# A change to a kernel

A Trainium2 kernel in raw Bass. Each change is traced through the code before it is run; then its result is given, and at the end why.

## The inputs

The reference program's inputs, by name, type and shape:

~~~text
x: float32 [4, 512, 256]
cond_1024: float32 [4, 256]
L0_cond_adaln_mamba_w: float32 [256, 768]
L0_cond_adaln_mamba_b: float32 [768]
L0_cond_adaln_mlp_w: float32 [256, 768]
L0_cond_adaln_mlp_b: float32 [768]
L0_cond_mlp_w1: float32 [256, 512]
L0_cond_mlp_w2: float32 [256, 512]
L0_cond_mlp_w3: float32 [512, 256]
L0_cond_fwd_in_w: float32 [256, 1024]
L0_cond_fwd_xproj_w: float32 [512, 640]
L0_cond_fwd_dt_bias: float32 [512]
L0_cond_fwd_A_log: float32 [512, 64]
L0_cond_fwd_D: float32 [512]
L0_cond_fwd_out_w: float32 [512, 256]
L0_cond_bwd_in_w: float32 [256, 1024]
L0_cond_bwd_xproj_w: float32 [512, 640]
L0_cond_bwd_dt_bias: float32 [512]
L0_cond_bwd_A_log: float32 [512, 64]
L0_cond_bwd_D: float32 [512]
L0_cond_bwd_out_w: float32 [512, 256]
L1_cond_mat_qkv_w: float32 [768, 256]
L1_cond_q_bias: float32 [256]
L1_cond_v_bias: float32 [256]
L1_cond_scale_mul: float32 [1, 16, 1, 1]
L1_cond_proj_w: float32 [256, 256]
L1_cond_proj_b: float32 [256]
L1_cond_ada_w: float32 [1536, 256]
L1_cond_ada_b: float32 [1536]
L1_cond_fc1_w: float32 [1024, 256]
L1_cond_fc1_b: float32 [1024]
L1_cond_fc2_w: float32 [256, 1024]
L1_cond_fc2_b: float32 [256]
~~~

## The kernel

This version passes the check below. Parts that the changes do not touch are left out, as marked.

~~~python
from contextlib import ExitStack
import concourse.bass as bass
from concourse import mybir
F32 = mybir.dt.float32
BF16 = mybir.dt.bfloat16
ALU = mybir.AluOpType
ACT = mybir.ActivationFunctionType
AX = mybir.AxisListType
P = 128
B = 4
L = 512
D = 256
DI = 512
NS = 64
HID = 512
FF = 1024
H = 16
HD = D // H
TT = L // P
KD = D // P
KI = DI // P
KH = HID // P
KF = FF // P
LANE = 32
HG = P // LANE
NG = H // HG
# ... lines 27 to 33 stand in the diff
PERIODS = UNITS // HG
S_PERIODS = (UNITS - LEAD) // S_STEP
Q_MAX_PERIOD = {HG * g - 2: g for g in range(1, NG)}
LANES_PERIOD = {HG * (g + 1) + 1: g for g in range(NG - 1)}
# ... lines 38 to 42 left out
HALF = ROWS // 2
SLOTS = 2
# ... lines 45 to 51 stand in the diff
DT_CAP = 30.0
IN_AT = (0, 1, 2, 4, 5, 6, 8, 9, 10, 12, 13, 14, 16, 17, 18, 20)
# ... lines 54 to 73 left out
EPS_MAMBA = 1e-5
EPS_LN = 1e-6
EPS_NORM = 1e-12
MAX_SCALE_MUL = 4.605170185988092
SHIFT, SCALE = 0, 1
GATE_MAMBA, GATE_MLP, GAMMA1, GAMMA2 = range(4)
Q_BIAS, V_BIAS, PROJ_B, FC2_B = range(4)
# ... lines 81 to 103 left out
def build(nc, inp, out):
    ctx = ExitStack()
    with ctx:
        def sb(name, shape, dtype=F32):
            return ctx.enter_context(nc.sbuf_tensor(name, shape, dtype))
        def sem(name):
            return ctx.enter_context(nc.semaphore(name))
        ident = sb("ident", [P, P])
# ... lines 112 to 114 left out
        mod = sb("mod", [P, 4, 2, KD, B])
        gate = sb("gate", [P, 4, D])
# ... lines 117 to 120 left out
        fc2_w = xproj_w[:].rearrange("p k n -> p (k n)")[:, 0:KF * D].rearrange("p (k d) -> p k d", d=D)
# ... lines 122 to 128 left out
        out_w = sb("out_w", [P, 2, KI, D])
        w3 = sb("w3", [P, KH, D])
        qkv_w = sb("qkv_w", [P, KD, 3 * D])
# ... lines 132 to 138 stand in the diff
        x_ahead = sb("x_ahead", [P, TT, D])
        stats = sb("stats", [P, TT, 6])
        mean_var = sb("mean_var", [P, TT, 2])
        var_eps = sb("var_eps", [P, TT])
        std = sb("std", [P, TT])
        rstd = sb("rstd", [P, TT])
        x_norm = sb("x_norm", [P, TT, D])
# ... lines 146 to 151 left out
        x_ssm, x_mlp = [part[:, 2 * i:2 * i + 2, :].rearrange("p r l -> p (r l)").rearrange("p (t d) -> p t d", d=D) for i in range(2)]
        x_att = x_ssm
# ... lines 154 to 165 left out
        y_chan = states[:, :, :].rearrange("p (a k) l -> p a k l", a=2)
# ... lines 167 to 172 left out
        gated = x_norm
        after_inflow = inflow_tok[:].rearrange("p a t c -> p (a t) c")
        qk = after_inflow[:, 0:TT, :]
        h_t = after_inflow[:, TT:TT + KD, :]
        qk_sq = state[:, :, :]
        v_ones = silu_z[:, 1, :, :].rearrange("p k (h e) -> p k h e", e=LANE)
        qk_pad = decay[:, :, :].rearrange("p r l -> p (r l)").rearrange("p (t g c) -> p t g c", t=TT, g=2 * NG)
        norm_sq = sb("norm_sq", [P, TT, 2 * H])
        norm = norm_sq
        norm_max = norm_sq
        norm_inv = sb("norm_inv", [P, TT, 2 * H])
        q_t = dt[:, 1, :, :]
        k_t = dtx_tok[:, 1, :, :]
        probs_t = [y_gated[:, i // KI, i % KI, :] for i in range(2 * KI)] + [states[:, KI + i, :] for i in range(KI)]
        o_lanes = c_rows[:].rearrange("p a j l -> p (a j) l")
# ... lines 188 to 194 stand in the diff
        banks = [ctx.enter_context(nc.psum_tensor(f"bank{i}", [P, 512], F32))[:] for i in range(8)]
        guest = banks[GUEST_BANK:GUEST_BANK + 2]
# ... lines 197 to 207 left out
        in_loaded = sem("in_loaded")
        out_stored = sem("out_stored")
# ... lines 210 to 215 stand in the diff
        a_exp_done = sem("a_exp_done")
        a_ready = sem("a_ready")
        cap_ready = sem("cap_ready")
        q_scale_ready = sem("q_scale_ready")
# ... lines 220 to 224 left out
        ln_stat = sem("ln_stat")
        ln_aggr = sem("ln_aggr")
        ln_var = sem("ln_var")
        ln_std = sem("ln_std")
        ln_rstd = sem("ln_rstd")
        ln_norm = sem("ln_norm")
        ln_turned = sem("ln_turned")
        ln_ready = sem("ln_ready")
        half_ready = sem("half_ready")
        ahead_stat = sem("ahead_stat")
        ahead_aggr = sem("ahead_aggr")
        ahead_var = sem("ahead_var")
        ahead_power = sem("ahead_power")
# ... lines 238 to 265 left out
        y_ready = sem("y_ready")
        y_turned = sem("y_turned")
# ... lines 268 to 291 stand in the diff
        q_max_ready = sem("q_max_ready")
        scores_t_mm = sem("scores_t_mm")
# ... lines 294 to 307 left out
        home = dict(cond=cond[:], mod_w=mod_w, mod_b=mod_b[:], gate_w=gate_w, gate_b=gate_b, dt_b=dt_b[:], a_log=a_log[:],
                    d_skip=d_skip[:], out_w=out_w[:], w3=w3[:], qkv_w=qkv_w[:], row_b=row_b[:], scale_mul=scale_mul[:],
                    proj_w=proj_w[:], fc1_b=fc1_b[:])
        ROW_INPUTS = ("gate_b", "row_b", "scale_mul")
        def load(eng, name, signal):
            src = inp[name].partition_broadcast(P) if name in ROW_INPUTS else inp[name]
            if name == "scale_mul":
                src = inp[name][0, :].partition_broadcast(P)
            eng.dma_start(home[name], src).then_inc(signal, 16)
        RES = 4
        x_of = [x_in, x_ssm, x_mlp, x_att, x_out]
# ... lines 319 to 335 left out
        def _(sp):
# ... lines 337 to 375 left out
            def batch(b, last):
                for r in range(0, BATCH_ROWS, HALF):
# ... lines 378 to 390 left out
                    if at == 24 and (d == 0 or not last):
                        sp.wait_ge(in_mm, (b * 2 + d + 2) * 2 * KI)
                    if at in (24, 26):
                        if d == 0 and not last:
                            load_in(0, (at - 24) // HALF)
                        elif (d == 0) == last:
                            load_fc1((at - 24) // HALF)
                    if at == 54 and (d == 0 or not last):
                        sp.wait_ge(b_tok_mm, b * 2 + d + 2)
# ... lines 400 to 403 left out
                sp.wait_ge(mlp_mm, (b + 1) * 2 * KH)
                sp.dma_start(fc2_w, inp["fc2_w"]).then_inc(fc2_loaded, 16)
                if not last:
                    sp.wait_ge(lanes_turned, (b + 1) * NG)
# ... lines 408 to 417 stand in the diff
            sp.wait_ge(out_stored, 16 * (B + 1))
        @block.gpsimd
        def _(pool):
            pool.memset(ident[:], 0.0).then_inc(ident_zero, 1)
            pool.wait_ge(ident_zero, 1)
            pool.affine_select(out=ident[:], in_=ident[:], compare_op=ALU.not_equal, fill=1.0, base=0,
                               pattern=[[-1, P]], channel_multiplier=1).then_inc(ident_ready, 1)
            pool.wait_ge(ident_ready, 1)
            pool.wait_ge(ssm_loaded, 16 * len(SSM))
            for d in range(2):
# ... lines 428 to 433 stand in the diff
            def prepare(n, d, s):
                if s in DTX_AT:
                    k = DTX_AT.index(s)
                    pool.wait_ge(dt_ready, n * KI + k + 1)
                    pool.tensor_tensor(dtx[:, k, :], dt[:, d, k, :], xs[:, k, :], ALU.mult).then_inc(dtx_ready, 1)
            def look_ahead(b, s):
                if s == AHEAD_POWER_AT:
                    pool.wait_ge(ahead_var, b + 1)
                    pool.tensor_tensor(rstd[:], var_eps[:], minus_half[:].to_broadcast([P, TT]), ALU.pow).then_inc(ahead_power, 1)
# ... lines 443 to 454 left out
            def batch(b, last):
# ... lines 456 to 463 left out
                pool.memset(qk_pad[:], 0.0).then_inc(pads_zero, 1)
                pool.wait_ge(pads_zero, b + 1)
                key_lanes = qk_pad[:, :, NG:2 * NG, :].rearrange("p t g (h e) -> p t (g h) e", e=LANE)
# ... lines 467 to 473 stand in the diff
        @block.scalar
        def _(act):
            act.wait_ge(first_loaded, 16 * len(FIRST))
            act.activation(silu_cond[:], cond[:], ACT.Silu).then_inc(cond_ready, 1)
# ... lines 478 to 491 stand in the diff
            def prepare(n, d, s):
# ... lines 493 to 500 left out
                if s in DT_EXP_AT:
# ... lines 502 to 505 left out
                    act.activation(part[:, k, :], part[:, k, :], ACT.Exp).then_inc(dt_exp, 1)
# ... lines 507 to 519 left out
            def look_ahead(b, s):
                if s == AHEAD_SHIFT_AT[1]:
                    act.wait_ge(ahead_turned, (b + 1) * KD)
                    act.activation(h_ssm[:, 1, :], guest[0], ACT.Identity, bias=mod[:, 0, SHIFT, 1, b:b + 1],
                                   scale=mod[:, 0, SCALE, 1, b:b + 1]).then_inc(h_high_ready, 1)
            def feed_scan(b, r):
# ... lines 526 to 535 left out
                act.activation(b_diag[:, r % SLOTS, :], ident[:], ACT.Copy,
                               scale=b_tok[:, d, TT - 1, s:s + 1]).then_inc(inflow_tok_ready, 1)
                for k in range(KI):
                    act.wait_ge(scanned, (row - SLOTS) * KI + k + 1 + TILE_CREDIT)
                    act.activation(decay[:, r % SLOTS * KI + k, :], dt[:, d, k, :], ACT.Exp,
                                   scale=a_neg[:, d, k, s:s + 1]).then_inc(decay_ready, 1)
# ... lines 542 to 546 left out
            def batch(b, last):
# ... lines 548 to 556 left out
                for k in range(KI):
                    act.wait_ge(y_turned, b * 2 * KI + k + 1)
                    act.activation(y_chan[:, 0, k, :], banks[k], ACT.Copy).then_inc(y_chan_act, 1)
                for k in range(KI // 2):
                    act.wait_ge(y_turned, b * 2 * KI + KI + k + 1)
                    act.activation(y_chan[:, 1, k, :], banks[KI + k], ACT.Copy).then_inc(y_chan_act, 1)
                ln(b, 1)
                for m in range(KH):
# ... lines 565 to 576 stand in the diff
                act.wait_ge(q_max_turned, b * NG + 1)
                act.activation(q_t[:, 0, :], banks[7], ACT.Copy).then_inc(q_max_ready, 1)
                for v in range(UNITS):
                    g, at = v // STEPS, v % STEPS
                    act.wait_ge(scores_t_mm, b * UNITS + v + 1)
                    if v >= len(probs_t):
                        act.wait_ge(pv_mm, b * NG * TT + (v - len(probs_t)) // HG + 1)
                    act.activation(probs_t[v % len(probs_t)], banks[S_BANKS + v % T_BANKS], ACT.Exp,
                                   scale=-1.0).then_inc(probs_t_ready, 1)
# ... lines 586 to 589 left out
                act.activation(o_t[:, 1, :], banks[1], ACT.Copy).then_inc(o_t_ready, 1)
# ... lines 591 to 597 left out
        def _(pe):
# ... lines 599 to 612 left out
            for b in range(B):
                for g in range(4):
# ... lines 615 to 618 left out
                    for kc in range(KD):
                        last = pe.matmul(banks[1 + u % 4][:, 0:D], c[:, kc, b:b + 1].to_broadcast([P, P]),
# ... lines 621 to 623 left out
            pe.wait_ge(mod_ready, 2)
# ... lines 625 to 638 stand in the diff
                    m, kc = at // KD, at % KD
# ... lines 640 to 647 left out
                    elif kc == 0:
                        pe.wait_ge(in_ready, n * 2 * KI + m - 1)
                    if m < KI:
                        lhs, rhs = in_w[:, kc, m * P:(m + 1) * P], h_ssm[:, kc, :]
                    else:
                        lhs, rhs = h_ssm[:, kc, (m - KI) * P:(m - KI + 1) * P], in_w[:, kc, DI:2 * DI]
# ... lines 654 to 717 left out
            def turn_inflow(b, r, k):
# ... lines 719 to 723 left out
                to = banks[k % INFLOW_BANKS]
# ... lines 725 to 743 left out
            def scan_row(b, r, last):
                d, s = r // NS, r % NS
                for k in range(KI):
# ... lines 747 to 756 left out
                    elif back >= 0:
                        sum_up(b, back // KI, back % KI)
                    if k == 1:
                        if d == 0 or not last:
# ... lines 761 to 779 stand in the diff
                    sum_up(b, back // KI, back % KI)
                pe.wait_ge(dtx_tok_ready, (b * 2 + (2 if last else 3)) * KI)
                for d in range(2):
                    if d == 1:
                        pe.wait_ge(y_ready, (b * 2 + 2) * TT)
                    for k in range(KI):
                        for t in range(TT):
# ... lines 787 to 804 stand in the diff
                for m in range(KH):
                    for w in range(2):
                        for kc in range(KD):
                            last = pe.matmul(banks[m + w * KH], w12[:, w, kc, m * P:(m + 1) * P], h_t[:, kc, :],
# ... lines 809 to 831 stand in the diff
                        return
                    owner = x - S_BANKS
                    for k, p in enumerate(TURN_PERIODS):
                        if turn_slot(p) == owner:
                            if p in Q_MAX_PERIOD:
                                pe.wait_ge(q_max_ready, b * NG + Q_MAX_PERIOD[p] + 1)
                            else:
                                pe.wait_ge(o_ready, b * NG + LANES_PERIOD[p] + 1)
# ... lines 840 to 843 left out
                def scores(u):
                    t, g, i = u % STEPS // HG, u // STEPS, u % HG
                    if u >= LEAD:
# ... lines 847 to 852 stand in the diff
                def turn_q_max(g, to):
                    pe.wait_ge(neg_ready, b * UNITS + (g + 1) * STEPS)
                    for t in range(TT):
                        last = pe.transpose(to[:, t * P:(t + 1) * P], qk_pad[:, t, g, :], ident[:])
                    last.then_inc(q_max_turned, 1)
                def scores_t(v):
# ... lines 859 to 866 stand in the diff
                    pe.matmul(banks[S_BANKS + v % T_BANKS], k_t[a, g, kt * P:(kt + 1) * P], q_t[a, g, :], start=True,
                              stop=True).then_inc(scores_t_mm, 1)
                def weigh(j):
                    g, kt = j // TT, j % TT
                    pe.wait_ge(probs_t_ready, b * UNITS + (j + 1) * HG)
                    if g and kt == 0:
                        pe.wait_ge(lanes_ready, b * NG + g)
                    for v in range(j * HG, (j + 1) * HG):
                        i = t_head(v)
                        last = pe.matmul(banks[7][i * LANE:(i + 1) * LANE, :], v_ones[:, kt, g * HG + i, :],
                                         probs_t[v % len(probs_t)], start=(kt == 0),
                                         stop=(kt == TT - 1), tile_position=(0, i * LANE))
                    last.then_inc(pv_mm, 1)
                def turn_lanes(g, to):
                    pe.wait_ge(lanes_ready, b * NG + g + 1)
                    for t in range(TT):
                        last = pe.transpose(to[:, t * P:(t + 1) * P], o_lanes[:, g, t * P:(t + 1) * P], ident[:])
# ... lines 884 to 890 stand in the diff
                    if j < S_PERIODS:
# ... lines 892 to 911 left out
                turn_lanes(NG - 1, turn_bank(PERIODS))
                pe.wait_ge(o_ready, (b + 1) * NG)
                for t in range(TT):
                    for f in range(KD):
# ... lines 916 to 922 stand in the diff
                    for kc in range(KD):
                        last = pe.matmul(banks[m], fc1_w[:, kc, m * P:(m + 1) * P], h_t[:, kc, :],
                                         start=(kc == 0), stop=(kc == KD - 1))
# ... lines 926 to 932 stand in the diff
        def _(dve):
            dve.wait_ge(first_loaded, 16 * len(FIRST))
            dve.wait_ge(mod_mm, 1)
            dve.tensor_tensor(mod[:].rearrange("p i w f b -> p (i w f) b"),
                              banks[0][:, 0:16 * B].rearrange("p (g b) -> p g b", b=B),
                              mod_b[:].rearrange("p i w f -> p (i w f)").unsqueeze(2).to_broadcast([P, 16, B]),
                              ALU.add).then_inc(mod_sum, 1)
            dve.wait_ge(mod_sum, 1)
            one_plus = mod[:, :, SCALE, :, :].rearrange("p i f b -> p i (f b)")
            dve.tensor_scalar(one_plus, one_plus, 1.0, None, ALU.add).then_inc(mod_ready, 1)
            dve.wait_ge(mod_ready, 1)
            ssm_mod = mod[:, 0, :, :, :].rearrange("p w f b -> p (w f b)")
            dve.tensor_scalar(ssm_mod, ssm_mod, 0.5, None, ALU.mult).then_inc(mod_ready, 1)
            for b in range(B):
                for g in range(4):
                    u = b * 4 + g
                    dve.wait_ge(gate_mm, u + 1)
                    dve.tensor_tensor(gate_all[:, b, g, :], banks[1 + u % 4][:, 0:D], gate_b[:, g, :],
                                      ALU.add).then_inc(gate_ready, 1)
            dve.wait_ge(a_exp_done, 1)
            dve.tensor_scalar(a_neg[:], a_exp[:], -1.0, None, ALU.mult).then_inc(a_ready, 1)
            dve.wait_ge(rest_loaded, 16 * len(REST))
            dve.tensor_scalar(scale_cap[:], scale_mul[:], MAX_SCALE_MUL, None, ALU.min).then_inc(cap_ready, 1)
# ... lines 956 to 1007 stand in the diff
                    dve.wait_ge(tanh_ready, n * 2 * KI + m + 1)
                    to = xs[:, m, :] if m < KI else silu_z[:, d, m - KI, :]
                    dve.scalar_tensor_tensor(to, part[:, m % KI, :], 1.0, guest[m % 2], ALU.add, ALU.mult).then_inc(in_ready, 1)
# ... lines 1011 to 1013 left out
                if s in DT_CAP_AT:
                    k = DT_CAP_AT.index(s)
                    dve.wait_ge(dt_mm, n * KI + k + 1)
                    dve.tensor_scalar(part[:, k, :], guest[(k + 1) % 2], dt_b[:, d, k:k + 1], DT_CAP,
                                      ALU.add, ALU.min).then_inc(dt_capped, 1)
                if s in DT_READY_AT:
                    k = DT_READY_AT.index(s)
                    dve.wait_ge(dt_log, n * KI + k + 1)
                    dve.scalar_tensor_tensor(dt[:, d, k, :], guest[(k + 1) % 2], dt_b[:, d, k:k + 1], part[:, k, :],
                                             ALU.add, ALU.max).then_inc(dt_ready, 1)
# ... lines 1024 to 1065 left out
            def batch(b, last):
# ... lines 1067 to 1081 left out
                dve.wait_ge(x_loaded, (b + 1) * 16)
                dve.wait_ge(gate_loaded, (b + 1) * 16)
# ... lines 1084 to 1133 stand in the diff
                    lane = i * LANE + HD
                    dve.tensor_reduce(qk_pad[:, t, g, lane:lane + 1], score_bank(u), AX.X,
                                      ALU.min).then_inc(neg_ready, 1)
                def divide(g, at):
                    o = at.rearrange("p (t i e) -> p t i e", t=TT, e=LANE)
                    dve.wait_ge(lanes_turned, b * NG + g + 1)
                    dve.reciprocal(sum_inv[:, g % 2, :, :], o[:, :, :, HD]).then_inc(sum_inv_ready, 1)
                    dve.wait_ge(sum_inv_ready, b * NG + g + 1)
                    dve.tensor_tensor(o_rows[:, :, g * HG * HD:(g + 1) * HG * HD].rearrange("p t (i e) -> p t i e", e=HD),
                                      o[:, :, :, 0:HD], sum_inv[:, g % 2, :, :].unsqueeze(3).to_broadcast([P, TT, HG, HD]),
                                      ALU.mult).then_inc(o_ready, 1)
                for u in range(LEAD):
                    least(u)
                for j in range(PERIODS):
# ... lines 1148 to 1150 left out
                    if j in Q_MAX_PERIOD:
                        g = Q_MAX_PERIOD[j]
                        dve.wait_ge(q_max_turned, b * NG + g + 1)
                        dve.tensor_copy(q_t[:, g, :], turn_bank(j)).then_inc(q_max_ready, 1)
                    if j in LANES_PERIOD:
                        divide(LANES_PERIOD[j], turn_bank(j))
# ... lines 1157 to 1165 stand in the diff
    import numpy as np
    import concourse.bacc as bacc
# ... lines 1168 to 1215 left out
~~~

## The check

Each version is built for the chip and then run in the instruction-level simulator with its race detector on. The run must end, and the outputs must be finite and agree with the reference within bounds. A version can fail by a data race, a semaphore race, a deadlock, NaN or inf, wrong values, a read of memory that it has not written, or a refusal by the build. The simulator fills memory that was never written with NaN and refuses most reads of bytes that still belong to an earlier tile. The race detector takes semaphore waits and drains, with what follows from them, as order. Queue order serves between TensorE's matmuls and transposes, except in the row-tile case below; on another engine it does not order a compute instruction's write after an earlier compute instruction's read, whatever the distance. It also counts as data races, when nothing orders them, two engines on one PSUM bank and 32-partition quadrant, reads included; two matmuls from different row tiles of one tiling mode into one bank and quadrant; and two Pool instructions in which different Q7 cores both read or both write the same 16 partitions, the cores being counted from each operand's start partition. A wait on an engine's compute instruction covers its earlier compute instructions. Most reads of SBUF or PSUM bytes last written under another tensor's name are refused, padding included.

## Change 1, to the kernel above

~~~diff
--- before.py
+++ after.py
@@ -27,7 +27,7 @@
 STEPS = TT * NG
 UNITS = TT * H
 LEAD = 31
-LEAD_BANKS = 7
+LEAD_BANKS = 6
 S_BANKS = 3
 T_BANKS = HG
 S_STEP = 3
@@ -45,7 +45,10 @@
 BATCH_ROWS = 2 * NS
 TILE_CREDIT = SLOTS * KI
 WEIGH_CREDIT = HALF * PAIRS + 1
-RES_CREDIT = 4
+LN_BANK = 6
+QK_BANK = 4
+TURN_BANK = 6
+LATE_TURN_AT = {1: 1, 4: 2, 7: 3}
 INFLOW_BANKS = 2
 GUEST_BANK = 2
 SUM_LAG = KI + 2
@@ -132,7 +135,7 @@
         row_b = sb("row_b", [P, 4, D])
         scale_mul = sb("scale_mul", [P, H])
         scale_cap = sb("scale_cap", [P, H])
-        q_scale = sb("q_scale", [P, H])
+        qk_scale = sb("qk_scale", [P, 2 * H])
         proj_w = sb("proj_w", [P, KD, D])
         fc1_b = sb("fc1_b", [P, KF])
         x_in = sb("x_in", [P, TT, D])
@@ -188,7 +191,6 @@
         sum_inv = sb("sum_inv", [P, 2, TT, HG])
         o_rows = state[:, 0:2, :].rearrange("p r l -> p (r l)").rearrange("p (t d) -> p t d", d=D)
         o_t = state[:, 2:2 + KD, :]
-        biased = dt[:, 1, 0:2, :].rearrange("p r l -> p (r l)").rearrange("p (t d) -> p t d", d=D)
         silu_a = state
         ab = after_inflow[:, 0:KH, :]
         gelu_h = y_gated[:, :, :, :].rearrange("p a k l -> p (a k) l")
@@ -210,6 +212,7 @@
         ident_zero = sem("ident_zero")
         ident_ready = sem("ident_ready")
         ones_ready = sem("ones_ready")
+        sign_ready = sem("sign_ready")
         pads_ready = sem("pads_ready")
         diag_ready = sem("diag_ready")
         cond_ready = sem("cond_ready")
@@ -268,24 +271,25 @@
         y_chan_act = sem("y_chan_act")
         y_chan_dve = sem("y_chan_dve")
         res_mm = sem("res_mm")
-        res_biased = sem("res_biased")
         res_gated = sem("res_gated")
         res_ready = sem("res_ready")
         mlp_mm = sem("mlp_mm")
         mlp_silu = sem("mlp_silu")
         mlp_ready = sem("mlp_ready")
         qkv_mm = sem("qkv_mm")
-        qk_ready = sem("qk_ready")
+        q_ready = sem("q_ready")
+        k_ready = sem("k_ready")
         v_ready = sem("v_ready")
         sq_ready = sem("sq_ready")
         norm_sq_ready = sem("norm_sq_ready")
         norm_ready = sem("norm_ready")
         norm_max_ready = sem("norm_max_ready")
         norm_inv_ready = sem("norm_inv_ready")
-        q_inv_ready = sem("q_inv_ready")
+        qk_inv_ready = sem("qk_inv_ready")
         qk_unit = sem("qk_unit")
         qk_turned = sem("qk_turned")
         qk_t_ready = sem("qk_t_ready")
+        q_t_first = sem("q_t_first")
         scores_mm = sem("scores_mm")
         neg_ready = sem("neg_ready")
         q_max_turned = sem("q_max_turned")
@@ -408,10 +412,10 @@
                     sp.wait_ge(fc1_mm, (b + 1) * KF)
                     for kc in range(KD):
                         load_in(1, kc)
-                    sp.wait_ge(res_mm, (b + 1) * RES * 2)
+                    sp.wait_ge(res_mm, (b + 1) * RES * TT)
                     for kc in range(KI):
                         load_xproj(1, kc)
-                sp.wait_ge(res_ready, (b * RES + RES) * 2)
+                sp.wait_ge(res_ready, (b + 1) * RES * TT)
                 sp.dma_start(out_rows[b], x_out[:]).then_inc(out_stored, 16)
             for b in range(B):
                 batch(b, b == B - 1)
@@ -428,6 +432,7 @@
                 for k in range(KI):
                     pool.tensor_scalar(d_diag[:, d, k, :], ident[:], d_skip[:, d, k:k + 1], None,
                                        ALU.mult).then_inc(diag_ready, 1)
+            pool.memset(qk_scale[:, H:2 * H], -1.0).then_inc(sign_ready, 1)
             pool.memset(minus_half[:], -0.5).then_inc(half_ready, 1)
             pool.wait_ge(half_ready, 1)
             pool.sem_inc(weighed, WEIGH_CREDIT)
@@ -467,7 +472,8 @@
                 pool.memset(key_lanes[:, :, :, HD:HD + 1], -1.0).then_inc(pads_ready, 1)
                 pool.memset(v_ones, 1.0).then_inc(ones_ready, 1)
                 for t in range(TT):
-                    pool.wait_ge(qk_ready, b * TT + t + 1)
+                    pool.wait_ge(q_ready, b * TT + t + 1)
+                    pool.wait_ge(k_ready, b * TT + t + 1)
                     pool.tensor_tensor(qk_sq[:, t, :], qk[:, t, :], qk[:, t, :], ALU.mult).then_inc(sq_ready, 1)
             for b in range(B):
                 batch(b, b == B - 1)
@@ -478,14 +484,20 @@
             act.wait_ge(ssm_loaded, 16 * len(SSM))
             act.activation(a_exp[:], a_log[:], ACT.Exp).then_inc(a_exp_done, 1)
             act.wait_ge(cap_ready, 1)
-            act.activation(q_scale[:], scale_cap[:], ACT.Exp).then_inc(q_scale_ready, 1)
+            act.activation(qk_scale[:, 0:H], scale_cap[:], ACT.Exp).then_inc(q_scale_ready, 1)
             def ln(b, i):
-                n = b * 3 + i - 1
-                act.wait_ge(ln_var, n + 1)
-                act.activation(std[:], var_eps[:], ACT.Sqrt).then_inc(ln_std, 1)
-                act.wait_ge(ln_turned, n + 1)
-                act.activation(h_t[:, 1, :], banks[1], ACT.Identity, bias=mod[:, i, SHIFT, 1, b:b + 1],
-                               scale=mod[:, i, SCALE, 1, b:b + 1]).then_inc(ln_ready, 1)
+                n = (b * 3 + i - 1) * TT
+                def shift(t):
+                    act.wait_ge(ln_turned, n + t + 1)
+                    for f in range(KD):
+                        act.activation(h_t[:, f, t * P:(t + 1) * P], banks[LN_BANK + t % 2][:, f * P:(f + 1) * P], ACT.Identity,
+                                       bias=mod[:, i, SHIFT, f, b:b + 1], scale=mod[:, i, SCALE, f, b:b + 1]).then_inc(ln_ready, 1)
+                for t in range(TT):
+                    act.wait_ge(ln_var, n + t + 1)
+                    act.activation(std[:, t:t + 1], var_eps[:, t:t + 1], ACT.Sqrt).then_inc(ln_std, 1)
+                    if t:
+                        shift(t - 1)
+                shift(TT - 1)
             act.wait_ge(mod_ready, 2)
             act.wait_ge(gate_ready, 4 * B)
             act.wait_ge(a_ready, 1)
@@ -565,12 +577,20 @@
                     act.wait_ge(mlp_mm, (b * KH + m) * 2 + 1)
                     act.activation(silu_a[:, m, :], banks[m], ACT.Silu).then_inc(mlp_silu, 1)
                 ln(b, 2)
-                act.wait_ge(norm_sq_ready, (b + 1) * TT)
-                act.activation(norm[:], norm_sq[:], ACT.Sqrt).then_inc(norm_ready, 1)
-                for i in range(0, 2 * NG, 2):
+                def root(t):
+                    act.wait_ge(norm_sq_ready, b * TT + t + 1)
+                    act.activation(norm[:, t, :], norm_sq[:, t, :], ACT.Sqrt).then_inc(norm_ready, 1)
+                for t in range(TT):
+                    act.wait_ge(q_ready, b * TT + t + 1)
+                    act.activation(qk[:, t, D:2 * D], banks[QK_BANK + t % 2][:, D:2 * D], ACT.Copy).then_inc(k_ready, 1)
+                    if t:
+                        root(t - 1)
+                root(TT - 1)
+                for i in range(1, 2 * NG):
+                    g = i // 2
                     act.wait_ge(qk_turned, b * 2 * NG + i + 1)
-                    to = q_t[:, i, :] if i < NG else k_t[:, i - NG, :]
-                    act.activation(to, banks[i], ACT.Copy).then_inc(qk_t_ready, 1)
+                    to = k_t[:, g, :] if i % 2 else q_t[:, g, :]
+                    act.activation(to, banks[TURN_BANK + i % 2], ACT.Copy).then_inc(qk_t_ready, 1)
                 def lanes(g):
                     act.wait_ge(pv_mm, (b * NG + g + 1) * TT)
                     act.activation(o_lanes[:, g, :], banks[7], ACT.Copy).then_inc(lanes_ready, 1)
@@ -625,14 +645,20 @@
             pe.wait_ge(a_ready, 1)
             pe.wait_ge(ssm_loaded, 16 * len(SSM))
             pe.wait_ge(diag_ready, 2 * KI)
+            def ln_turn(b, i, t):
+                n = (b * 3 + i - 1) * TT + t
+                pe.wait_ge(ln_norm, n + 1)
+                if t > 1:
+                    pe.wait_ge(ln_ready, (n - 1) * KD)
+                for f in range(KD):
+                    last = pe.transpose(banks[LN_BANK + t % 2][:, f * P:(f + 1) * P], x_norm[:, t, f * P:(f + 1) * P], ident[:])
+                last.then_inc(ln_turned, 1)
+            def ln_wait(b, i, t):
+                pe.wait_ge(ln_ready, ((b * 3 + i - 1) * TT + t + 1) * KD)
             def ln(b, i):
-                n = b * 3 + i - 1
-                for t in range(TT):
-                    pe.wait_ge(ln_norm, n * TT + t + 1)
-                    for f in range(KD):
-                        last = pe.transpose(banks[f][:, t * P:(t + 1) * P], x_norm[:, t, f * P:(f + 1) * P], ident[:])
-                last.then_inc(ln_turned, 1)
-                pe.wait_ge(ln_ready, (n + 1) * KD)
+                for t in range(TT):
+                    ln_turn(b, i, t)
+                ln_wait(b, i, TT - 1)
             def prepare(n, d, s, ahead=None, first=False):
                 if s in IN_AT:
                     at = IN_AT.index(s)
@@ -761,19 +787,19 @@
                             prepare(b * 2 + d + 1, 1 - d, s, b + 2 if d == 0 and not last else None)
                         if d == 0 and not last:
                             look_ahead(b + 1, s, b * 2 + 1)
-            def residual_rows(lhs, rhs, steps):
-                for t in range(TT):
-                    for c in range(steps):
-                        last = pe.matmul(banks[t // 2][:, (t % 2) * D:(t % 2 + 1) * D], lhs(c, t), rhs(c),
-                                         start=(c == 0), stop=(c == steps - 1))
-                    if t % 2:
-                        last.then_inc(res_mm, 1)
+            def residual_tile(t, lhs, rhs, steps, bias=None):
+                to = banks[t][:, 0:D]
+                if bias is not None:
+                    pe.matmul(to, ident[0:1, 0:1].to_broadcast([1, P]), row_b[0:1, bias, :], start=True, stop=False)
+                for c in range(steps):
+                    last = pe.matmul(to, lhs(c, t), rhs(c), start=(c == 0 and bias is None), stop=(c == steps - 1))
+                last.then_inc(res_mm, 1)
             for at in range(NS):
                 look_ahead(0, at, None)
             for at in range(NS):
                 prepare(0, 0, at, first=True)
             def batch(b, last):
-                pe.wait_ge(res_biased, b * 4 + RES_CREDIT)
+                pe.wait_ge(res_gated, b * RES * TT)
                 for r in range(BATCH_ROWS):
                     scan_row(b, r, last)
                 for back in range(BATCH_ROWS * KI - SUM_LAG, BATCH_ROWS * KI):
@@ -787,18 +813,17 @@
                             last = pe.transpose(banks[d * KI + k][:, t * P:(t + 1) * P], y_tok[:, d, t, k * P:(k + 1) * P], ident[:])
                         last.then_inc(y_turned, 1)
                 pe.wait_ge(y_chan_act, b * 6 + KI)
-                for d in range(2):
+                for k in range(KI):
+                    for t in range(TT):
+                        pe.matmul(banks[t][:, 0:D], y_chan[:, 0, k, t * P:(t + 1) * P], out_w[:, 0, k, :],
+                                  start=(k == 0), stop=False)
+                pe.wait_ge(y_chan_act, b * 6 + KI + KI // 2)
+                pe.wait_ge(y_chan_dve, (b + 1) * (KI // 2))
+                for t in range(TT):
                     for k in range(KI):
-                        if d == 1:
-                            if k < KI // 2:
-                                pe.wait_ge(y_chan_act, b * 6 + KI + k + 1)
-                            else:
-                                pe.wait_ge(y_chan_dve, b * 2 + k - 1)
-                        for t in range(TT):
-                            last = pe.matmul(banks[t][:, 0:D], y_chan[:, d, k, t * P:(t + 1) * P], out_w[:, d, k, :],
-                                             start=(d == 0 and k == 0), stop=(d == 1 and k == KI - 1))
-                            if d == 1 and k == KI - 1 and t % 2:
-                                last.then_inc(res_mm, 1)
+                        last = pe.matmul(banks[t][:, 0:D], y_chan[:, 1, k, t * P:(t + 1) * P], out_w[:, 1, k, :],
+                                         start=False, stop=(k == KI - 1))
+                    last.then_inc(res_mm, 1)
                 ln(b, 1)
                 pe.wait_ge(rest_loaded, 16 * len(REST))
                 pe.wait_ge(w12_loaded, 32 * (b + 1))
@@ -809,23 +834,33 @@
                                              start=(kc == 0), stop=(kc == KD - 1))
                         last.then_inc(mlp_mm, 1)
                 pe.wait_ge(mlp_ready, (b + 1) * KH)
-                residual_rows(lambda c, t: ab[:, c, t * P:(t + 1) * P], lambda c: w3[:, c, :], KH)
-                ln(b, 2)
-                for t in range(TT):
+                for t in range(TT):
+                    if t == TT - 1:
+                        ln_turn(b, 2, 0)
+                    residual_tile(t, lambda c, t: ab[:, c, t * P:(t + 1) * P], lambda c: w3[:, c, :], KH)
+                for t in range(TT):
+                    if t + 1 < TT:
+                        ln_turn(b, 2, t + 1)
+                    ln_wait(b, 2, t)
+                    if t > 1:
+                        pe.wait_ge(k_ready, b * TT + t - 1)
                     for kc in range(KD):
-                        pe.matmul(banks[t], h_t[:, kc, t * P:(t + 1) * P], qkv_w[:, kc, 0:2 * D],
+                        pe.matmul(banks[QK_BANK + t % 2], h_t[:, kc, t * P:(t + 1) * P], qkv_w[:, kc, 0:2 * D],
                                   start=(kc == 0), stop=(kc == KD - 1))
                     for kc in range(KD):
-                        last = pe.matmul(banks[4 + t][:, 0:D], h_t[:, kc, t * P:(t + 1) * P], qkv_w[:, kc, 2 * D:3 * D],
-                                         start=(kc == 0), stop=(kc == KD - 1))
+                        last = pe.matmul(banks[t][:, 0:D], h_t[:, kc, t * P:(t + 1) * P], qkv_w[:, kc, 2 * D:3 * D], start=(kc == 0), stop=(kc == KD - 1))
                     last.then_inc(qkv_mm, 1)
+                def turn_heads(g):
+                    for i in range(2):
+                        if g:
+                            pe.wait_ge(qk_t_ready, b * (2 * NG - 1) + 2 * (g - 1) + i)
+                        for t in range(TT):
+                            pe.wait_ge(qk_unit, b * TT + t + 1)
+                            last = pe.transpose(banks[TURN_BANK + i][:, t * P:(t + 1) * P], qk_pad[:, t, i * NG + g, :], ident[:])
+                        last.then_inc(qk_turned, 1)
+                turn_heads(0)
                 pe.wait_ge(v_ready, (b + 1) * TT)
-                for i in range(2 * NG):
-                    for t in range(TT):
-                        pe.wait_ge(qk_unit, b * TT + t + 1)
-                        last = pe.transpose(banks[i][:, t * P:(t + 1) * P], qk_pad[:, t, i, :], ident[:])
-                    last.then_inc(qk_turned, 1)
-                pe.wait_ge(qk_t_ready, (b + 1) * 2 * NG)
+                pe.wait_ge(q_t_first, b + 1)
                 def slot_free(x):
                     if x < S_BANKS:
                         pe.wait_ge(neg_ready, b * UNITS + lead_last(x) + 1)
@@ -847,6 +882,8 @@
                         slot_free(score_slot(u))
                     elif u >= LEAD_BANKS:
                         pe.wait_ge(neg_ready, b * UNITS + u - LEAD_BANKS + 1)
+                    if u % STEPS == 0:
+                        pe.wait_ge(qk_t_ready, b * (2 * NG - 1) + 2 * g + 1)
                     a = slice(i * LANE, (i + 1) * LANE)
                     pe.matmul(score_bank(u), q_t[a, g, t * P:(t + 1) * P], k_t[a, g, :], start=True,
                               stop=True).then_inc(scores_mm, 1)
@@ -859,8 +896,10 @@
                     g, kt, i = v // STEPS, v % STEPS // HG, t_head(v)
                     if v % STEPS == 0:
                         pe.wait_ge(q_max_ready, b * NG + g + 1)
-                    if v < T_BANKS:
+                    if v < LEAD_BANKS - S_BANKS:
                         pe.wait_ge(neg_ready, b * UNITS + lead_last(S_BANKS + v) + 1)
+                    elif v < T_BANKS:
+                        pe.wait_ge(qk_t_ready, (b + 1) * (2 * NG - 1))
                     else:
                         pe.wait_ge(probs_t_ready, b * UNITS + v - T_BANKS + 1)
                     a = slice(i * LANE, (i + 1) * LANE)
@@ -884,7 +923,10 @@
                     last.then_inc(lanes_turned, 1)
                 for u in range(LEAD):
                     scores(u)
+                    if u in LATE_TURN_AT:
+                        turn_heads(LATE_TURN_AT[u])
                     if u == STEPS + LEAD_BANKS - 1:
+                        pe.wait_ge(qk_t_ready, (b + 1) * (2 * NG - 1))
                         turn_q_max(0, banks[7])
                 for j in range(PERIODS):
                     v, u = j * HG, LEAD + j * S_STEP
@@ -916,7 +958,8 @@
                         last = pe.transpose(banks[f][:, t * P:(t + 1) * P], o_rows[:, t, f * P:(f + 1) * P], ident[:])
                 last.then_inc(o_turned, 1)
                 pe.wait_ge(o_t_ready, (b + 1) * KD)
-                residual_rows(lambda c, t: o_t[:, c, t * P:(t + 1) * P], lambda c: proj_w[:, c, :], KD)
+                for t in range(TT):
+                    residual_tile(t, lambda c, t: o_t[:, c, t * P:(t + 1) * P], lambda c: proj_w[:, c, :], KD, PROJ_B)
                 ln(b, 3)
                 pe.wait_ge(fc1_loaded, 16 * KD * (b + 1))
                 for m in range(KF):
@@ -926,7 +969,8 @@
                     last.then_inc(fc1_mm, 1)
                 pe.wait_ge(fc1_ready, (b + 1) * KF)
                 pe.wait_ge(fc2_loaded, 16 * (b + 1))
-                residual_rows(lambda c, t: gelu_h[:, c, t * P:(t + 1) * P], lambda c: fc2_w[:, c, :], KF)
+                for t in range(TT):
+                    residual_tile(t, lambda c, t: gelu_h[:, c, t * P:(t + 1) * P], lambda c: fc2_w[:, c, :], KF, FC2_B)
             for b in range(B):
                 batch(b, b == B - 1)
         @block.vector
@@ -956,52 +1000,34 @@
             dve.wait_ge(gate_ready, 4 * B)
             dve.wait_ge(mod_ready, 2)
             dve.wait_ge(q_scale_ready, 1)
+            dve.wait_ge(sign_ready, 1)
             dve.sem_inc(scanned, TILE_CREDIT)
-            dve.sem_inc(res_biased, RES_CREDIT)
-            def ln(b, i, x, eps):
-                n = b * 3 + i - 1
-                dve.wait_ge(ln_stat, (n + 1) * TT)
-                for t in range(TT):
+            def residual(b, i, g, t):
+                n = (b * RES + i) * TT + t
+                dve.wait_ge(res_mm, n + 1)
+                dve.tensor_tensor(gated[:, t, :], banks[t][:, 0:D], gate[:, g, :], ALU.mult).then_inc(res_gated, 1)
+                dve.wait_ge(res_gated, n + 1)
+                dve.tensor_tensor(x_of[i + 1][:, t, :], x_of[i][:, t, :], gated[:, t, :], ALU.add).then_inc(res_ready, 1)
+            def normalise(b, i, t):
+                n = (b * 3 + i) * TT + t
+                dve.wait_ge(ln_std, n + 1)
+                dve.reciprocal(rstd[:, t:t + 1], std[:, t:t + 1]).then_inc(ln_rstd, 1)
+                dve.wait_ge(ln_rstd, n + 1)
+                dve.tensor_scalar(x_norm[:, t, :], x_of[i + 1][:, t, :], mean_var[:, t, 0:1], rstd[:, t:t + 1],
+                                  ALU.subtract, ALU.mult).then_inc(ln_norm, 1)
+            def residual_ln(b, i, g, eps):
+                for t in range(TT):
+                    n = (b * 3 + i) * TT + t
+                    residual(b, i, g, t)
+                    dve.wait_ge(res_ready, (b * RES + i) * TT + t + 1)
+                    dve.bn_stats(stats[:, t, :], x_of[i + 1][:, t, :]).then_inc(ln_stat, 1)
+                    if t:
+                        normalise(b, i, t - 1)
+                    dve.wait_ge(ln_stat, n + 1)
                     dve.bn_aggr(mean_var[:, t, :], stats[:, t, :]).then_inc(ln_aggr, 1)
-                dve.wait_ge(ln_aggr, (n + 1) * TT)
-                dve.tensor_scalar(var_eps[:], mean_var[:, :, 1], eps, None, ALU.add).then_inc(ln_var, 1)
-                dve.wait_ge(ln_std, n + 1)
-                dve.reciprocal(rstd[:], std[:]).then_inc(ln_rstd, 1)
-                dve.wait_ge(ln_rstd, n + 1)
-                for t in range(TT):
-                    dve.tensor_scalar(x_norm[:, t, :], x[:, t, :], mean_var[:, t, 0:1], rstd[:, t:t + 1],
-                                      ALU.subtract, ALU.mult).then_inc(ln_norm, 1)
-                dve.wait_ge(ln_turned, n + 1)
-                dve.tensor_scalar(h_t[:, 0, :], banks[0], mod[:, i, SCALE, 0, b:b + 1], mod[:, i, SHIFT, 0, b:b + 1],
-                                  ALU.mult, ALU.add).then_inc(ln_ready, 1)
-            def add_up(b, i, n, tiles):
-                dve.wait_ge(res_gated, n + 1)
-                dve.tensor_tensor(x_of[i + 1][:, tiles, :], x_of[i][:, tiles, :], gated[:, tiles, :],
-                                  ALU.add).then_inc(res_ready, 1)
-                if i + 1 < RES:
-                    dve.wait_ge(res_ready, n + 1)
-                    for t in range(tiles.start, tiles.stop):
-                        dve.bn_stats(stats[:, t, :], x_of[i + 1][:, t, :]).then_inc(ln_stat, 1)
-            def residual(b, i, g, bias=None):
-                for p in range(2):
-                    n = (b * RES + i) * 2 + p
-                    tiles = slice(2 * p, 2 * p + 2)
-                    dve.wait_ge(res_mm, n + 1)
-                    if i == 0:
-                        for t in range(2 * p, 2 * p + 2):
-                            last = dve.tensor_tensor(gated[:, t, :], banks[t][:, 0:D], gate[:, g, :], ALU.mult)
-                        last.then_inc(res_gated, 1)
-                        add_up(b, i, n, tiles)
-                        continue
-                    src = banks[p].rearrange("p (t d) -> p t d", d=D)
-                    if bias is not None:
-                        dve.tensor_tensor(biased[:, tiles, :], src, row_b[:, bias:bias + 1, :].to_broadcast([P, 2, D]),
-                                          ALU.add).then_inc(res_biased, 1)
-                        dve.wait_ge(res_biased, b * 4 + (2 if i == 3 else 0) + p + 1 + RES_CREDIT)
-                        src = biased[:, tiles, :]
-                    dve.tensor_tensor(gated[:, tiles, :], src, gate[:, g, :].unsqueeze(1).to_broadcast([P, 2, D]),
-                                      ALU.mult).then_inc(res_gated, 1)
-                    add_up(b, i, n, tiles)
+                    dve.wait_ge(ln_aggr, n + 1)
+                    dve.tensor_scalar(var_eps[:, t:t + 1], mean_var[:, t, 1:2], eps, None, ALU.add).then_inc(ln_var, 1)
+                normalise(b, i, TT - 1)
             def prepare(n, d, s):
                 if s in TANH_AT:
                     m = TANH_AT.index(s)
@@ -1084,50 +1110,47 @@
                 for k in range(KI // 2, KI):
                     dve.wait_ge(y_turned, b * 2 * KI + KI + k + 1)
                     dve.tensor_copy(y_chan[:, 1, k, :], banks[KI + k]).then_inc(y_chan_dve, 1)
-                residual(b, 0, GATE_MAMBA)
-                ln(b, 1, x_ssm, EPS_MAMBA)
+                residual_ln(b, 0, GATE_MAMBA, EPS_MAMBA)
                 dve.wait_ge(out_stored, 16 * (b + 1))
                 for m in range(KH):
                     dve.wait_ge(mlp_silu, b * KH + m + 1)
                     dve.wait_ge(mlp_mm, (b * KH + m + 1) * 2)
                     dve.tensor_tensor(ab[:, m, :], banks[4 + m], silu_a[:, m, :], ALU.mult).then_inc(mlp_ready, 1)
-                residual(b, 1, GATE_MLP)
-                ln(b, 2, x_mlp, EPS_LN)
+                residual_ln(b, 1, GATE_MLP, EPS_LN)
                 dve.wait_ge(ones_ready, b + 1)
                 def sum_squares(t):
                     dve.wait_ge(sq_ready, b * TT + t + 1)
                     dve.tensor_reduce(norm_sq[:, t, :], qk_sq[:, t, :].rearrange("p (h e) -> p h e", e=HD), AX.X,
                                       ALU.add).then_inc(norm_sq_ready, 1)
+                def unit(t):
+                    dve.wait_ge(norm_ready, b * TT + t + 1)
+                    dve.tensor_scalar(norm_max[:, t, :], norm[:, t, :], EPS_NORM, None, ALU.max).then_inc(norm_max_ready, 1)
+                    dve.wait_ge(norm_max_ready, b * TT + t + 1)
+                    dve.reciprocal(norm_inv[:, t, :], norm_max[:, t, :]).then_inc(norm_inv_ready, 1)
+                    dve.wait_ge(norm_inv_ready, b * TT + t + 1)
+                    dve.tensor_tensor(norm_inv[:, t, :], norm_inv[:, t, :], qk_scale[:], ALU.mult).then_inc(qk_inv_ready, 1)
+                    dve.wait_ge(qk_inv_ready, b * TT + t + 1)
+                    pad = qk_pad[:, t, :, :].rearrange("p g (h e) -> p (g h) e", e=LANE)
+                    dve.tensor_tensor(pad[:, :, 0:HD], qk[:, t, :].rearrange("p (h e) -> p h e", e=HD),
+                                      norm_inv[:, t, :].unsqueeze(2).to_broadcast([P, 2 * H, HD]),
+                                      ALU.mult).then_inc(qk_unit, 1)
+                dve.wait_ge(pads_ready, b + 1)
                 for t in range(TT):
                     dve.wait_ge(qkv_mm, b * TT + t + 1)
-                    dve.tensor_tensor(qk[:, t, 0:D], banks[t][:, 0:D], row_b[:, Q_BIAS, :], ALU.add)
-                    dve.tensor_copy(qk[:, t, D:2 * D], banks[t][:, D:2 * D]).then_inc(qk_ready, 1)
-                    dve.tensor_tensor(v_ones[:, t, :, 0:HD], banks[4 + t][:, 0:D].rearrange("p (h e) -> p h e", e=HD),
+                    dve.tensor_tensor(qk[:, t, 0:D], banks[QK_BANK + t % 2][:, 0:D], row_b[:, Q_BIAS, :],
+                                      ALU.add).then_inc(q_ready, 1)
+                    dve.tensor_tensor(v_ones[:, t, :, 0:HD], banks[t][:, 0:D].rearrange("p (h e) -> p h e", e=HD),
                                       row_b[:, V_BIAS, :].rearrange("p (h e) -> p h e", e=HD),
                                       ALU.add).then_inc(v_ready, 1)
                     if t:
                         sum_squares(t - 1)
+                    if t > 1:
+                        unit(t - 2)
                 sum_squares(TT - 1)
-                dve.wait_ge(norm_ready, b + 1)
-                dve.tensor_scalar(norm_max[:], norm[:], EPS_NORM, None, ALU.max).then_inc(norm_max_ready, 1)
-                dve.wait_ge(norm_max_ready, b + 1)
-                dve.reciprocal(norm_inv[:], norm_max[:]).then_inc(norm_inv_ready, 1)
-                dve.wait_ge(norm_inv_ready, b + 1)
-                dve.tensor_tensor(norm_inv[:, :, 0:H], norm_inv[:, :, 0:H],
-                                  q_scale[:].unsqueeze(1).to_broadcast([P, TT, H]), ALU.mult).then_inc(q_inv_ready, 1)
-                dve.tensor_scalar(norm_inv[:, :, H:2 * H], norm_inv[:, :, H:2 * H], -1.0, None,
-                                  ALU.mult).then_inc(q_inv_ready, 1)
-                dve.wait_ge(q_inv_ready, (b + 1) * 2)
-                dve.wait_ge(pads_ready, b + 1)
-                for t in range(TT):
-                    pad = qk_pad[:, t, :, :].rearrange("p g (h e) -> p (g h) e", e=LANE)
-                    dve.tensor_tensor(pad[:, :, 0:HD], qk[:, t, :].rearrange("p (h e) -> p h e", e=HD),
-                                      norm_inv[:, t, :].unsqueeze(2).to_broadcast([P, 2 * H, HD]),
-                                      ALU.mult).then_inc(qk_unit, 1)
-                for i in range(1, 2 * NG, 2):
-                    dve.wait_ge(qk_turned, b * 2 * NG + i + 1)
-                    to = q_t[:, i, :] if i < NG else k_t[:, i - NG, :]
-                    dve.tensor_copy(to, banks[i]).then_inc(qk_t_ready, 1)
+                unit(TT - 2)
+                unit(TT - 1)
+                dve.wait_ge(qk_turned, b * 2 * NG + 1)
+                dve.tensor_copy(q_t[:, 0, :], banks[TURN_BANK]).then_inc(q_t_first, 1)
                 def least(u):
                     t, g, i = u % STEPS // HG, u // STEPS, u % HG
                     dve.wait_ge(scores_mm, b * UNITS + u + 1)
@@ -1157,9 +1180,9 @@
                 divide(NG - 1, turn_bank(PERIODS))
                 dve.wait_ge(o_turned, b + 1)
                 dve.tensor_copy(o_t[:, 0, :], banks[0]).then_inc(o_t_ready, 1)
-                residual(b, 2, GAMMA1, PROJ_B)
-                ln(b, 3, x_att, EPS_LN)
-                residual(b, 3, GAMMA2, FC2_B)
+                residual_ln(b, 2, GAMMA1, EPS_LN)
+                for t in range(TT):
+                    residual(b, 3, GAMMA2, t)
             for b in range(B):
                 batch(b, b == B - 1)
 def kernel(**inputs):
~~~

### Trace

1. Hunks in order.
 - Constants: LEAD_BANKS 7 to 6; new LN_BANK 6, QK_BANK 4, TURN_BANK 6, LATE_TURN_AT; RES_CREDIT goes.
 - SBUF: `qk_scale` [P, 32] replaces `q_scale`; `biased` goes.
 - Semaphores: `res_biased` goes; `qk_ready` splits into `q_ready` and `k_ready`; `q_inv_ready` becomes `qk_inv_ready`; `q_t_first` and `sign_ready` are new.
 - SP: `res_mm` and `res_ready` count 16 per batch.
 - Pool: -1 memset, two waits before the squares.
 - ScalarE: layer norm per tile from banks 6/7; copies k from banks 4/5; roots per tile; seven head copies from banks 6/7.
 - TensorE: `ln_turn`, `residual_tile` with a bias matmul, y projection reordered, qkv in banks 4/5 and t, heads turned late.
 - VectorE: residual, norm and qk scaling per tile.

2. Counts. `residual` waits `res_mm` at (b*4+i)*4+t+1. PE increments it once per tile in all four residuals, so 16 per batch. SP waits at (b+1)*16 for both semaphores, matching. `ln_ready` gets KD=2 per tile from ScalarE only, 24 per batch; `ln_wait(b,2,3)` at b=0 asks (4+3+1)*2=16, which is two norms of 8. `qk_t_ready` gets 7 per batch, `q_t_first` 1.

3. Does `pe.wait_ge(res_gated, b * RES * TT)` lose the barrier that the credit gave at b=0? It passes at 0. The startup gate reads of banks 1..4 precede all VectorE `prepare` work, and PE's `prepare(0, ...)` waits `in_ready` at n*8+m-1, up to 6, before the batch. A wait covers earlier instructions, so the gate reads are ordered. At b=1 the wait is 16, past the FC2 reads of banks 0..3, which now include guest banks 2 and 3. The final add is not covered, but it touches only SBUF; the old `res_biased` wait was earlier still, and next-batch VectorE work follows it. The exact row where `part` is rewritten is left out.

4. y projection. d=0 writes banks 0..3 after `y_chan_act` b*6+4, all four copies from those banks. d=1 waits b*6+6 and `y_chan_dve` (b+1)*2, covering the reads of banks 4..7. Four groups are open at once, but in four banks, so no start clears another's bits. `last` for each t is the d=1, k=3 matmul.

5. Norm banks. Tile 0 goes to bank 6, tile 1 to 7, tile 2 to 6 again. `pe.wait_ge(ln_ready, (n - 1) * KD)` at n=2 asks 2: both ScalarE reads of tile 0. At n=3 it asks 4. The next norm's tiles 0 and 1 follow `ln_wait` on tile 3. Before ln 1, banks 6/7 are freed by `y_chan_dve`; before ln 2, by `mlp_ready`; before ln 3, by the waits on o_ready and o_t_ready that follow all attention reads.

6. VectorE hazards, `gated` being `x_norm`. Tile t: multiply, wait `res_gated`, add, wait `res_ready`, stats. `normalise(t)` overwrites gated[:, t] only after that `res_ready` wait. Next residual's gated write waits `res_mm`, issued after the transposes that read x_norm. `mean_var` and `rstd` reads finish before `ln_norm`, which PE waited before the later `res_mm`. ScalarE rewrites std column t after a later `ln_var`, whose issuer had finished the old reciprocal. Closed.

7. Does ln 2 interleaving deadlock? PE issues residual tiles 0,1,2, then `ln_turn(b,2,0)`. It needs normalise(0), which runs in VectorE trip 1 and needs only `res_mm` for tiles 0 and 1 plus the first root. Then tile 3. In the qkv loop t=0: turn 1, wait tile 0. ScalarE shifts tile 0 after root 1, needing `ln_var` of tile 1. t=2: turn 3 is issued before `k_ready >= b*4+1`, and ScalarE needs turn 3 to leave `ln`. The order works. t=3 asks 2.

8. qkv banks. Bank 4 is reused at t=2 after `k_ready` 1; ScalarE copied k only after `q_ready`, so both reads are done and never overlap. V overwrites banks[t]; `ln_wait(b,2,t)` follows `ln_norm`, after VectorE's residual read. qk shares slots 0..3 with `ab`, but the first write waits `qkv_mm`, after all w3 matmuls. h_t sits in slots 4..5.

9. qk scaling. VectorE trip t=2 does `sum_squares(1)`, then `unit(0)`, needing root(0), done in ScalarE's trip 1 from `norm_sq_ready` 1. At the end, roots 2 and 3 follow their sums. `qk_scale` halves come from Exp (`q_scale_ready`) and the Pool memset (`sign_ready`), both waited. Moving the pads wait forward adds no cycle: Pool signals pads before ones, and `ones_ready` was already waited there.

10. Head turns. Turn index 2g+i lands in bank 6+i. Index 0 goes to VectorE, 1..7 to ScalarE. `turn_heads(1)`, i=0 reuses bank 6 after `q_t_first`; i=1 waits +1, copy 1 of bank 7. g=2 waits +2, +3; g=3 waits +4, +5: each names the copy that emptied the bank. `scores` at u=0 asks +1 (k0), u=16 asks +3 (q1, k1), and u=32 and 48 ask +5 and +7. All turns happen by u=7, before `least(16)` writes a group 1 lane, so the untransposed query pad stays zero.

11. Score banks. The lead's `u - LEAD_BANKS + 1` credit matches rotation over six banks; `score_bank` and `lead_last` are left out. Banks 0..3 are free by `v_ready`, 4 and 5 by `qk_unit`, which follows both the k and q reads. At u=21 scores waits 21-6+1=16, exactly group 0's minima, and `qk_t_ready` 7 frees bank 7 for `turn_q_max`. `scores_t` v=0..2 use banks 3..5 with `lead_last`; v=3 uses bank 6 and waits all seven copies.

12. Bias matmul: lhsT `ident[0:1, 0:1].to_broadcast([1, P])` is [1,128] of ones, rhs [1,256], output [128,256] in one bank. The Trainium skill's PSUM page gives this pattern, start on the first only and later matmuls adding. Ident is ready by `diag_ready`, row_b by `rest_loaded`. Could K=1 followed by K=128 count as different row tiles? Both start at row 0 and they are not two tiles of one mode, so the stated conflict does not apply. Earlier K=32 score writes to banks 0..3 are separated by `neg_ready` and, for `scores_t` in bank 3, by `probs_t_ready`. The value (xW + bias)*gate equals the old one.

13. Weighing: no printed line fails in counts, banks, operands or values. The riskiest new access is the reuse of banks 6/7 for late head turns beside the scores, closed by `pe.wait_ge(qk_t_ready, b * (2 * NG - 1) + 2 * (g - 1) + i)` with `q_t_first`. What remains is the K=1 bias group and unprinted uses of the rescaled counts. The forecast is a pass.

Verdict before the run: it passes the check (chance of passing: 82 in 100).

### Result

The version passed the check. It also gave the right result on a Trainium2 chip.

## Why change 1 passed

A near version failed with a data race:

~~~text
PsumBankConflict: PSUM bank conflict (core 0): PE WRITE(bank6) and the earlier Activation READ(bank6) both use PSUM bank 6, partitions 0-31, and nothing orders them: the earlier instruction is Activation instruction #1101 and engine PE is only synchronized with Activation instructions through #1100.
Prior Instruction I-5294 : ACT Activation wait:S[ln_turned]>=1 out=[dt.float32@inflow_tok_set+2048:[[3072, 128], [1, 128]]] in=[dt.float32@bank6_set:[[512, 128], [1, 128]], dt.float32@mod_set+16:[[64, 128], [1, 1]], dt.float32@mod_set+24:[[64, 128], [1, 1]], 0] func=ActivationFunctionType.Identity  update:S[ln_ready]++1
[cut]
~~~

From that version to this one (the hunks that bear on the fault; 8 others are left out):

~~~diff
--- before.py
+++ after.py
@@ -492,6 +490,6 @@
                 def shift(t):
                     act.wait_ge(ln_turned, n + t + 1)
-                    for f in range(0 if t < TT - 1 else KD - 1, KD):
-                        act.activation(h_t[:, f, t * P:(t + 1) * P], banks[LN_BANK + f][:, t * P:(t + 1) * P], ACT.Identity,
+                    for f in range(KD):
+                        act.activation(h_t[:, f, t * P:(t + 1) * P], banks[LN_BANK + t % 2][:, f * P:(f + 1) * P], ACT.Identity,
                                        bias=mod[:, i, SHIFT, f, b:b + 1], scale=mod[:, i, SCALE, f, b:b + 1]).then_inc(ln_ready, 1)
                 for t in range(TT):
@@ -649,13 +647,13 @@
             pe.wait_ge(diag_ready, 2 * KI)
             def ln_turn(b, i, t):
-                pe.wait_ge(ln_norm, (b * 3 + i - 1) * TT + t + 1)
+                n = (b * 3 + i - 1) * TT + t
+                pe.wait_ge(ln_norm, n + 1)
+                if t > 1:
+                    pe.wait_ge(ln_ready, (n - 1) * KD)
                 for f in range(KD):
-                    last = pe.transpose(banks[LN_BANK + f][:, t * P:(t + 1) * P], x_norm[:, t, f * P:(f + 1) * P], ident[:])
+                    last = pe.transpose(banks[LN_BANK + t % 2][:, f * P:(f + 1) * P], x_norm[:, t, f * P:(f + 1) * P], ident[:])
                 last.then_inc(ln_turned, 1)
             def ln_wait(b, i, t):
-                n = b * 3 + i - 1
-                pe.wait_ge(ln_ready, n * LN_ACT + min((t + 1) * KD, LN_ACT))
-                if t == TT - 1:
-                    pe.wait_ge(ln_low_ready, n + 1)
+                pe.wait_ge(ln_ready, ((b * 3 + i - 1) * TT + t + 1) * KD)
             def ln(b, i):
                 for t in range(TT):
~~~

The new overlap is the easiest place to break. ScalarE's `shift(0)` reads layer-norm output from PSUM while TensorE may already be transposing tile 1. Here `banks[LN_BANK + t % 2]` puts tile 0 in bank 6 and tile 1 in bank 7. Before tile 2 returns to bank 6, `pe.wait_ge(ln_ready, (n - 1) * KD)` asks for 2 in the first norm, which is both ScalarE reads of tile 0. Tile 3 asks for 4 before it returns to bank 7.

The near version chose the bank by feature half: `banks[LN_BANK + f][:, t * P:(t + 1) * P]`. Every tile therefore wrote bank 6 as well as bank 7, in other columns, and its `ln_turn` had no `ln_ready` wait. The message shows ScalarE's read of bank 6 after `ln_turned>=1`, that is tile 0, half 0 of the first norm. TensorE was synchronized only through Activation #1100, one short of that read, #1101. The TensorE write is not identified further; likely it is tile 1's transpose.

The deciding rule comes from the check and the Trainium skill's PSUM page: two engines on one bank and quadrant conflict even at disjoint columns. Separate banks remove the overlap, and the wait orders each reuse. That page describes a real hardware collision. This version also gave the right result on the chip; the near version on a chip is not run.

The trace in hindsight. The forecast was right. Step 5 decided it: bank 6 for tile 0, bank 7 for tile 1, then waits of 2 and 4 before tiles 2 and 3 reuse them. Step 13 ranks the late head turns as riskiest, while the near run broke at the norm banks that step 5 had closed. The result settles the K=1 bias matmul of step 12, on simulator and chip. Step 11 took the bank rotation from `score_bank` and `lead_last`, which are left out, and step 3 left open the row at which `part` is rewritten. The run met no fault in either.

To carry over. When a whole-tensor PSUM handoff is split into tiles so that writer and reader overlap, check that tiles in flight lie in different banks, not just different columns, and that each bank's reuse waits for the reader of its earlier tile.
